# A change to a kernel

A Trainium2 kernel in Tile. Each change is traced through the code before it is run; then its result is given, and at the end why.

## The inputs

The reference program's inputs, by name, type and shape:

~~~text
L0_attn_a_x: float32 [2, 1024, 512]
L0_attn_a_w_in: float32 [2560, 512]
L0_attn_a_w_out: float32 [512, 512]
L0_attn_b_Wq1: float32 [512, 512]
L0_attn_b_Wq2: float32 [512, 512]
L0_attn_b_Wk: float32 [512, 512]
L0_attn_b_Wv: float32 [512, 512]
L0_attn_b_Wlam: float32 [512, 16]
L0_attn_b_Wo: float32 [512, 512]
L0_ffn_w_gate_up: float32 [4096, 512]
L0_ffn_w_proj: float32 [512, 2048]
~~~

## The kernel

This version passes the check below. Parts that the changes do not touch are left out, as marked.

~~~python
import math
from contextlib import ExitStack
import concourse.bass as bass
import concourse.tile as tile
from concourse import mybir
from concourse.bass import ts
from concourse.masks import make_identity
from concourse._compat import with_exitstack
F32 = mybir.dt.float32
F32R = mybir.dt.float32r
BF = mybir.dt.bfloat16
AF = mybir.ActivationFunctionType
ALU = mybir.AluOpType
AX = mybir.AxisListType
P = 128
D = 512
NKC = D // P
NT = 2048
NTT = NT // P
SEQ = 1024
BLK = 512
TPB = BLK // P
NBLK = NT // BLK
HD = 32
CHUNK = 64
CPB = BLK // CHUNK
FF = 2048
NF = FF // P
LN_EPS = 1e-5
RMS_EPS = 1.1920928955078125e-07
A_MIN, A_MAX = 0.6, 0.9995
PREFIX_MIN = 1e-6
TERNARY_CUT = 0.501953125
SCALE_MIN = 1e-8
MASKED = -1e30
# ... lines 36 to 51 left out
):
    nc = tc.nc
    const = ctx.enter_context(tc.tile_pool(name="const", bufs=1))
    xpool = ctx.enter_context(tc.tile_pool(name="xres", bufs=1))
    ps_pools = []
    def open_psum(s, name):
        ps_pools.append((
            s.enter_context(tc.tile_pool(name=f"ps_big_{name}", bufs=2, space=bass.MemoryType.PSUM)),
            s.enter_context(tc.tile_pool(name=f"ps_bank_{name}", bufs=4, space=bass.MemoryType.PSUM)),
        ))
    def big(name):
        return ps_pools[-1][0].tile([P, 2, BLK], F32, tag="big", name=name)
    def bank(name):
        return ps_pools[-1][1].tile([P, BLK], F32, tag="bank", name=name)
    xres = [xpool.tile([P, D], F32, tag=f"x{i}", name=f"x{i}") for i in range(NTT)]
    def load_x(lo, hi):
        for i in range(lo, hi):
            nc.sync.dma_start(out=xres[i], in_=x[ts(i, P), :])
    load_x(0, TPB)
    ident = const.tile([P, P], F32, name="ident")
    make_identity(nc, ident)
    ident16 = const.tile([P, P], BF, name="ident16")
    make_identity(nc, ident16)
    groupmean = const.tile([P, P], BF, name="groupmean")
# ... lines 76 to 78 left out
    ffmean = const.tile([P, 1], F32, name="ffmean")
    nc.vector.memset(ffmean, 1.0 / FF)
    two = const.tile([P, 1], F32, name="two")
    nc.vector.memset(two, 2.0)
    ln_eps = const.tile([P, 1], F32, name="ln_eps")
    nc.vector.memset(ln_eps, LN_EPS)
    rms_eps = const.tile([P, 1], F32, name="rms_eps")
    nc.vector.memset(rms_eps, RMS_EPS)
    def layernorm_stats(pool, tiles, name):
        n = len(tiles)
        mv = pool.tile([P, n, 2], F32, tag="ln_mv", name=f"mv_{name}")
        for j, i in enumerate(tiles):
            st = pool.tile([P, 6], F32, tag="ln_st", name=f"st_{name}_{j}")
            nc.vector.bn_stats(st, xres[i])
            nc.vector.bn_aggr(mv[:, j, :], st)
        rstd = pool.tile([P, n], F32, tag="ln_rstd", name=f"rstd_{name}")
        nc.scalar.activation(rstd, mv[:, :, 1], AF.Sqrt, bias=ln_eps)
        nc.vector.reciprocal(rstd, rstd)
        return mv, rstd
    def normal_transposed(pool, i, j, mv, rstd, name, psum=bank):
        xn = pool.tile([P, D], F32, tag="xn", name=f"xn_{name}")
        nc.vector.tensor_scalar(
            xn, xres[i], mv[:, j, 0:1], rstd[:, j : j + 1], ALU.subtract, ALU.mult
        )
        pt = psum(f"xnt_{name}")
        for c in range(NKC):
            nc.tensor.transpose(pt[:, ts(c, P)], xn[:, ts(c, P)], ident)
        return pt.rearrange("p (c t) -> p c t", c=NKC)
    with ExitStack() as s:
        open_psum(s, "a")
        wa = s.enter_context(tc.tile_pool(name="wa", bufs=1))
        ap_ = s.enter_context(tc.tile_pool(name="a_act", bufs=2))
        w_sec = []
        for i in range(5):
            w = wa.tile([P, NKC, D], F32, tag=f"w_in{i}", name=f"w_in{i}")
# ... lines 114 to 119 left out
        w_out = wa.tile([P, NKC, D], F32, name="w_out")
        nc.sync.dma_start(out=w_out, in_=w_out_t.rearrange("(c p) n -> p c n", p=P))
        load_x(2 * TPB, NTT)
        headmean = wa.tile([P, NKC, 16], F32, name="headmean")
        nc.gpsimd.memset(headmean, 1.0 / HD)
        for base, sign in ((0, 1), (HD - 1, -1)):
# ... lines 126 to 129 left out
        headrow = wa.tile([16, NKC, P], F32, name="headrow")
        nc.gpsimd.memset(headrow, 1.0)
        for base, sign in ((0, 1), (HD - 1, -1)):
# ... lines 133 to 136 left out
        goes_on = wa.tile([P, BLK], F32, name="goes_on")
# ... lines 138 to 140 left out
        for i in range(2):
            z = wa.tile([P, BLK], F32, name=f"a_start{i}")
            nc.gpsimd.memset(z, 0.0)
            a_start.append(z)
        def a_input(t):
            tiles = range(t * TPB, (t + 1) * TPB)
            mv, rstd = layernorm_stats(ap_, tiles, f"a{t}")
            xt = ap_.tile([P, NKC, BLK], F32, tag="xt", name=f"a_xt{t}")
            for j, i in enumerate(tiles):
                pt = normal_transposed(ap_, i, j, mv, rstd, f"a{i}")
                nc.scalar.copy(xt[:, :, ts(j, P)], pt)
            return xt
        def project(po, w, c, xt):
            for k in range(NKC):
                nc.tensor.matmul(
                    po, w[:, k, ts(c, P)], xt[:, k, :], start=(k == 0), stop=(k == NKC - 1)
                )
        before = [None] * NKC
        xt = a_input(0)
        for t in range(NBLK):
            q = ap_.tile([P, NKC, BLK], F32, tag="q", name=f"q{t}", bufs=1)
            pss = bank(f"pss{t}")
            for c in range(NKC):
# ... lines 164 to 166 left out
                sq = ap_.tile([P, BLK], F32, tag="sq", name=f"sq{t}_{c}")
# ... lines 168 to 171 left out
            rq = ap_.tile([16, BLK], F32, tag="rq", name=f"rq{t}")
            nc.scalar.activation(rq, pss[:16, :], AF.Sqrt, bias=rms_eps[:16])
            nc.vector.reciprocal(rq, rq)
            yt = ap_.tile([P, NKC, BLK], F32, tag="yt", name=f"yt{t}", bufs=1)
            for c in range(NKC):
# ... lines 177 to 182 left out
                u = ap_.tile([P, BLK], F32, tag="u", name=f"u{n}")
                nc.scalar.activation(u, kv[:, 0, :], AF.Tanh)
                v = ap_.tile([P, BLK], F32, tag="v", name=f"v{n}")
                nc.scalar.copy(v, kv[:, 1, :])
                a = ap_.tile([P, BLK], F32, tag="a", name=f"a{n}")
                nc.scalar.activation(a, ag[:, 0, :], AF.Sigmoid, bias=two)
                gate = ap_.tile([P, BLK], F32, tag="gate", name=f"gate{n}")
# ... lines 190 to 195 left out
                prefix = ap_.tile([P, BLK], F32, tag="prefix", name=f"prefix{n}")
                nc.vector.tensor_tensor_scan(prefix, a, start, 0.0, ALU.mult, ALU.add)
                inv = ap_.tile([P, BLK], F32, tag="inv", name=f"inv{n}")
# ... lines 199 to 201 left out
                acc = ap_.tile([P, BLK], F32, tag="acc", name=f"acc{n}")
                nc.vector.tensor_tensor_scan(acc, goes_on, u, 0.0, ALU.mult, ALU.add)
                state = ap_.tile([P, CPB + 1], F32, tag=f"state{c}", name=f"state{n}")
# ... lines 205 to 226 left out
                qn = ap_.tile([P, BLK], F32, tag="qn", name=f"qn{n}")
# ... lines 228 to 243 left out
    kept = ctx.enter_context(tc.tile_pool(name="kept", bufs=1, space=bass.MemoryType.DRAM))
    w_kept = [kept.tile([P, 3, D], F32R, tag=f"wk{f}", name=f"w_kept{f}") for f in range(NF)]
    def ternary(pool, dst, src, name):
        w32 = pool.tile([P, D], F32, tag="w32", name=f"w32_{name}", bufs=3)
        nc.sync.dma_start(out=w32, in_=src)
        w16 = pool.tile([P, D], BF, tag="w16", name=f"w16_{name}")
        nc.scalar.copy(w16, w32)
        mag = pool.tile([P, D], BF, tag="mag", name=f"mag_{name}")
        nc.scalar.activation(mag, w32, AF.Abs)
        sign = pool.tile([P, D], BF, tag="sign", name=f"sign_{name}")
# ... lines 254 to 256 left out
        scale = pool.tile([P, D], BF, tag="scale", name=f"scale_{name}")
        nc.vector.tensor_scalar(scale, pm, SCALE_MIN, None, ALU.max)
        q = pool.tile([P, D], BF, tag="q", name=f"q_{name}")
# ... lines 260 to 263 left out
        wq = pool.tile([P, D], BF, tag="wq", name=f"wq_{name}")
        nc.gpsimd.tensor_add(wq, q, w16)
        nc.scalar.copy(dst, wq)
    def ternary_chunk(pool, f, w):
        for e, src in enumerate((
            w_gu[f].rearrange("p c n -> p (c n)"),
            w_gu[NF + f].rearrange("p c n -> p (c n)"),
            w_pt[ts(f, P), :],
        )):
            ternary(pool, w[:, e, :], src, f"{'gud'[e]}{f}")
        nc.sync.dma_start(out=w_kept[f].bitcast(F32), in_=w.bitcast(F32))
    rings = []
    def ring(name):
        return rings[-1].tile([P, BLK], F32, tag="ring", name=name)
    def feed_forward(which, with_quant, store):
        with ExitStack() as s:
            wqp = s.enter_context(tc.tile_pool(name=f"wq{which}", bufs=1))
            ws = [wqp.tile([P, 3, D], F32R, tag=f"w{f}", name=f"w{which}_{f}") for f in range(NF)]
            fp = s.enter_context(tc.tile_pool(name=f"ff{which}", bufs=2))
            rings.append(
                s.enter_context(
                    tc.tile_pool(name=f"ff_ring{which}", bufs=4, space=bass.MemoryType.PSUM)
                )
            )
            ps_out = s.enter_context(
                tc.tile_pool(name=f"ff_out{which}", bufs=1, space=bass.MemoryType.PSUM)
            )
            def ff_input(t):
                tiles = range(t * TPB, (t + 1) * TPB)
                mv, rstd = layernorm_stats(fp, tiles, f"f{which}_{t}")
                xs = fp.tile([P, 2, NKC, BLK], F32R, tag="xs", name=f"xs{which}_{t}")
                for j, i in enumerate(tiles):
                    n = f"f{which}_{i}"
                    pt = normal_transposed(fp, i, j, mv, rstd, n, ring)
                    hi, lo = (xs[:, e, :, ts(j, P)] for e in range(2))
                    nc.scalar.copy(hi, pt)
                    nc.vector.tensor_sub(lo, pt, hi.bitcast(F32))
                return xs
            def gate_up(t, f, xs, ssq):
# ... lines 303 to 311 left out
                h = fp.tile([P, BLK], F32, tag="h", name=f"h{n}")
                nc.scalar.activation(h, pg, AF.Silu)
                nc.vector.tensor_mul(h, h, pu)
                hp = fp.tile([P, 2, BLK], F32R, tag="hs", name=f"hs{n}", bufs=3)
# ... lines 316 to 319 left out
                else:
                    sq = fp.tile([P, BLK], F32, tag="sq", name=f"sq{n}")
# ... lines 322 to 324 left out
            def down(f, hp, po):
                for j in range(TPB):
                    for e in range(2):
                        nc.tensor.matmul(
                            po[j], hp[:, e, ts(j, P)], ws[f][:, 2, :],
                            start=(f == 0 and e == 0), stop=(f == NF - 1 and e == 1),
                        )
            def finish_block(t, ssq, po):
# ... lines 333 to 337 left out
                inv = fp.tile([P, TPB], F32, tag="inv", name=f"inv{which}_{t}")
# ... lines 339 to 354 left out
            def down_one():
                t, f, hp, po, ssq = waiting.pop(0)
                down(f, hp, po)
                if f == NF - 1:
                    finish_block(t, ssq, po)
            for t in range(NBLK):
                ssq = fp.tile([P, BLK], F32, tag="ssq", name=f"ssq{which}_{t}")
                po = [
                    ps_out.tile([P, BLK], F32, tag=f"out{j}", name=f"f_out{which}_{t}_{j}")
# ... lines 364 to 379 left out
    NQ = SEQ // P
    NG = 4
    NH = 16
    QB = BLK // P
    HV = HD + 1
    with ExitStack() as s:
        b1 = s.enter_context(tc.tile_pool(name="b_one", bufs=1))
        b2 = s.enter_context(tc.tile_pool(name="b_two", bufs=2))
        ps_ring = s.enter_context(
            tc.tile_pool(name="b_ring", bufs=3, space=bass.MemoryType.PSUM)
        )
        ps_y = s.enter_context(tc.tile_pool(name="b_y", bufs=2, space=bass.MemoryType.PSUM))
        kd = s.enter_context(tc.tile_pool(name="b_dram", bufs=2, space=bass.MemoryType.DRAM))
        def banks(name, dtype=F32):
            return ps_ring.tile(
                [P, 2, BLK if dtype == F32 else 2 * BLK], dtype, tag="ring", name=name
            )
        causal = b1.tile([P, P], F32, name="causal")
# ... lines 398 to 402 left out
        ones = b1.tile([P, P], BF, name="ones")
        nc.gpsimd.memset(ones, 1.0)
        head_of = b1.tile([32 + NH, NKC, P], F32, name="head_of")
        nc.gpsimd.memset(head_of, 0.0)
        for base in (0, 32):
# ... lines 408 to 411 left out
        rows_of = [slice(0, NH), slice(32, 32 + NH)]
        maxima = []
        for i in range(4):
            m = b1.tile([P, QB, P], BF, name=f"maxima{i}")
            nc.gpsimd.memset(m, 0.0)
            maxima.append(m)
        w_l = b1.tile([P, NKC, NH], F32, name="w_l")
        nc.sync.dma_start(out=w_l, in_=wlam.rearrange("(c p) n -> p c n", p=P))
        val = b1.tile([P, NQ, NH, HV], F32, name="val")
        nc.gpsimd.memset(val[:, :, :, HD:HV], 1.0)
        pairs = [
# ... lines 423 to 425 left out
        xts, scratch, stacks, nmax, lams, totals, shares = {}, {}, {}, {}, {}, {}, {}
        def load_weights(b, g):
            w = b2.tile([P, NKC, D], F32, tag="w", name=f"w_qk{b}_{g}")
            src = wq1 if g < 2 else wq2
            nc.sync.dma_start(
                out=w[:, :, 0:256],
                in_=src[:, ts(g % 2, 256)].rearrange("(c p) n -> p c n", p=P),
            )
            nc.sync.dma_start(
                out=w[:, :, 256:384], in_=wk[:, ts(g, P)].rearrange("(c p) n -> p c n", p=P)
            )
            return w
        def normalise(b):
            tiles = range(b * NQ, (b + 1) * NQ)
            mv, rstd = layernorm_stats(b2, tiles, f"b{b}")
            xt = b1.tile([P, NKC, SEQ], F32, tag="xt", name=f"b_xt{b}")
            for j, i in enumerate(tiles):
                pt = normal_transposed(
                    b2, i, j, mv, rstd, f"b{i}", lambda n: banks(n)[:, 0, :]
                )
                nc.scalar.copy(xt[:, :, ts(j, P)], pt)
            xts[b] = xt
        def values(b, w_v):
            xt = xts[b]
            for j in range(NQ):
                pv = banks(f"pv{b}_{j}")[:, 0, :]
                for k in range(NKC):
                    nc.tensor.matmul(
                        pv, xt[:, k, ts(j, P)], w_v[:, k, :], start=(k == 0), stop=(k == NKC - 1)
                    )
                nc.vector.tensor_copy(
                    val[:, j, :, 0:HD], pv.rearrange("p (h d) -> p h d", d=HD)
                )
        def load_values(b):
            w_v = b2.tile([P, NKC, D], F32, tag="w", name=f"w_v{b}")
            nc.sync.dma_start(out=w_v, in_=wv.rearrange("(c p) n -> p c n", p=P))
            return w_v
        def lambdas(b):
            po = banks(f"pl{b}")
            for e in range(2):
                for k in range(NKC):
                    nc.tensor.matmul(
                        po[rows_of[1], e, :], w_l[:, k, :], xts[b][:, k, ts(e, BLK)],
                        start=(k == 0), stop=(k == NKC - 1),
                    )
            lam = b1.tile([32 + NH, SEQ], F32, tag="lam", name=f"lam{b}")
            nc.scalar.activation(
                lam[rows_of[1]], po[rows_of[1]].rearrange("p e n -> p (e n)"), AF.Sigmoid
            )
            lams[b] = lam
        def project(b, g, kind, w):
            n = f"{b}_{g}_{kind}"
            po = banks(f"pq{n}")
            for e in range(2):
                for k in range(NKC):
                    nc.tensor.matmul(
                        po[:, e, :], w[:, k, ts(kind, P)], xts[b][:, k, ts(e, BLK)],
                        start=(k == 0), stop=(k == NKC - 1),
                    )
            po = po.rearrange("p e n -> p (e n)")
            parts = b2.tile([P, 2, SEQ], F32R, tag="parts", name=f"parts{n}", bufs=1)
            hi, lo = parts[:, 0, :], parts[:, 1, :]
            if kind == 2:
                nc.scalar.copy(hi, po)
                nc.vector.tensor_sub(lo, po, hi.bitcast(F32))
            else:
                scale = 1.0 / math.sqrt(HD)
                nc.scalar.mul(hi, po, scale)
                nc.vector.scalar_tensor_tensor(
                    lo, po, scale, hi.bitcast(F32), ALU.mult, ALU.subtract
                )
            sc = kd.tile([4, 2, HD, SEQ], F32, tag=f"sc{kind}", name=f"sc{n}")
            for e in range(2):
                for i in range(4):
                    nc.sync.dma_start(
                        out=sc[i, e], in_=parts[ts(i, HD), e, :].bitcast(F32)
                    )
            scratch[b, g, kind] = sc
        def load_stack(b, g, kind, i):
            n = f"{b}_{g}_{kind}_{i}"
            sc = scratch[b, g, kind]
            if kind == 2:
                st = b2.tile([P, SEQ], F32R, tag="ks", name=f"ks{n}", bufs=4)
                for r in range(4):
                    nc.sync.dma_start(out=st[ts(r, HD)].bitcast(F32), in_=sc[i, r // 2])
            else:
                st = b2.tile([P, SEQ], F32R, tag="qs", name=f"qs{n}", bufs=6)
                for r in range(2):
                    nc.sync.dma_start(
                        out=st[ts(r, 2 * HD)].bitcast(F32),
                        in_=sc[i].rearrange("e d n -> (e d) n"),
                    )
            stacks[b, g, kind, i] = st
        def load_stacks(pair):
            b, g, p, par = pair
            for e in range(2):
                if par == 0:
                    load_stack(b, g, 2, 2 * p + e)
                load_stack(b, g, par, 2 * p + e)
        def operands(pair, e):
            b, g, p, par = pair
            i = 2 * p + e
            return stacks[b, g, 2, i], stacks[b, g, par, i], 4 * g + i
        def name(pair):
            return "_".join(map(str, pair))
        def maximum_unit(pair, u):
            if u == 0:
                nmax[pair] = b2.tile([P, NQ, 2], F32, tag="nmax", name=f"nmax{name(pair)}")
            jobs = [(j, None) for j in range(QB)]
            jobs += [(j, e) for j in range(QB, NQ) for e in range(2)]
            j, which = jobs[u]
            po = banks(f"s{name(pair)}_{u}")
            nk = (j + 1) * P
            for e in (0, 1) if which is None else (which,):
                ks, qs, _ = operands(pair, e)
                for lo in range(0, nk, BLK):
                    hi = min(nk, lo + BLK)
                    dst = po[:, e if which is None else lo // BLK, 0 : hi - lo]
                    nc.tensor.matmul(dst, qs[:, ts(j, P)], ks[:, lo:hi], start=True, stop=True)
            if which is None:
                diagonal = po[:, :, ts(j, P)]
                nc.vector.tensor_tensor(
                    diagonal, diagonal, causal.unsqueeze(1).to_broadcast([P, 2, P]), ALU.add
                )
                nc.vector.tensor_reduce(
                    nmax[pair][:, j, :], po[:, :, :nk], AX.X, ALU.max, negate=True
                )
            else:
                diagonal = po[:, 1, nk - BLK - P : nk - BLK]
                nc.vector.tensor_add(diagonal, diagonal, causal)
                nc.vector.tensor_reduce(
                    nmax[pair][:, j, which : which + 1],
                    po.rearrange("p e n -> p (e n)")[:, :nk], AX.X, ALU.max, negate=True,
                )
        turned = {}
        n_maxima = [0]
        def split_maxima(pair, half):
            m = maxima[n_maxima[0] % 4]
            n_maxima[0] += 1
            src = nmax[pair][:, ts(half, QB), :]
            part = m.rearrange("p j (e r) -> p j e r", r=HD)[:, :, 0:2, 0:3]
            rest = b2.tile([P, QB, 2], F32, tag="mrest", name=f"mrest{name(pair)}_{half}")
            nc.gpsimd.tensor_copy(part[:, :, :, 0], src)
            nc.gpsimd.tensor_sub(rest, src, part[:, :, :, 0])
            nc.gpsimd.tensor_copy(part[:, :, :, 1], rest)
            nc.gpsimd.tensor_sub(part[:, :, :, 2], rest, part[:, :, :, 1])
            turned[pair, half] = m
        def turn_maxima(pair, half):
            m = turned[pair, half]
            po = banks(f"mt{name(pair)}_{half}", BF)[:, 0, 0:BLK]
            for j in range(QB):
                nc.tensor.transpose(po[:, ts(j, P)], m[:, j, :], ident16)
            mt = b2.tile([P, BLK], BF, tag="mt", name=f"mt_s{name(pair)}_{half}", bufs=4)
            nc.vector.tensor_copy(mt, po)
            turned[pair, half] = mt
        units = [(qb, kb) for qb in range(2) for kb in range((qb + 1) * QB)]
        outs = {}
        def weights_unit(pair, u):
            qb, kb = units[u]
            lo = max(0, kb - qb * QB) * P
            nq = BLK - lo
            q0 = qb * BLK + lo
            po = banks(f"t{name(pair)}_{u}")
            diagonal = kb >= qb * QB
            for e in range(2):
                ks, qs, _ = operands(pair, e)
                nc.tensor.matmul(
                    po[:, e, :nq], ks[:, ts(kb, P)], qs[:, q0 : q0 + nq], start=True, stop=False
                )
            for e in range(2):
                parts = slice(HD * e, HD * e + 3)
                nc.tensor.matmul(
                    po[:, e, :nq], ones[parts], turned[pair, qb][parts, lo:],
                    start=False, stop=True,
                )
            pr = b2.tile([P, 2, BLK], F32, tag="pr", name=f"pr{name(pair)}_{u}", bufs=4)
            nc.scalar.activation(pr[:, :, :nq], po[:, :, :nq], AF.Exp)
            if diagonal:
                nc.gpsimd.affine_select(
                    out=pr[:, :, :P], in_=pr[:, :, :P], compare_op=ALU.is_ge, fill=0.0, base=0,
                    pattern=[[0, 2], [1, P]], channel_multiplier=-1,
                )
            return pr
        def weigh(pair, u, pr):
            b, g, p, par = pair
            qb, kb = units[u]
            lo = max(0, kb - qb * QB) * P
            if kb == 0:
                outs[pair] = ps_y.tile([P, BLK], F32, tag="y", name=f"y{name(pair)}_{qb}")
            y = outs[pair]
            last = kb == (qb + 1) * QB - 1
            for e in range(2):
                h = operands(pair, e)[2]
                nc.tensor.matmul(
                    y[64 * e : 64 * e + HV, lo:], val[:, kb, h, :], pr[:, e, : BLK - lo],
                    start=(kb == 0), stop=last,
                )
            if not last:
                return
            ys = b2.tile([P, BLK], F32, tag="ys", name=f"ys{name(pair)}_{qb}")
            c = g % 2
            if par == 0 and p == 0 and g % 2 == 0 and qb == 0:
                if g == 0:
                    totals[b] = b1.tile([32 + NH, SEQ], F32, tag="tot", name=f"tot{b}")
                    nc.gpsimd.memset(totals[b], 1.0)
                shares[b, g // 2] = b1.tile(
                    [P, NKC, SEQ], F32, tag=f"share{g // 2}", name=f"share{b}_{g // 2}"
                )
            for e in range(2):
                i = 2 * p + e
                rows = slice(64 * e, 64 * e + HV)
                nc.scalar.copy(ys[rows], y[rows])
                nc.sync.dma_start(
                    out=shares[b, g // 2][ts(i, HD), 2 * c + par, ts(qb, BLK)],
                    in_=ys[64 * e : 64 * e + HD],
                )
                h = 8 * c + 2 * i + par
                nc.sync.dma_start(
                    out=totals[b][32 * (g // 2) + h : 32 * (g // 2) + h + 1, ts(qb, BLK)],
                    in_=ys[64 * e + HD : 64 * e + HV],
                )
        def divide(b):
            for e in range(2):
                part = totals[b][:, ts(e, BLK)]
                nc.vector.reciprocal(part, part)
            part = totals[b][rows_of[1]]
            nc.vector.tensor_mul(part, part, lams[b][rows_of[1]])
        def combine(b, c, e):
            r = banks(f"r{b}_{c}_{e}")
            for half in range(2):
                nc.tensor.matmul(
                    r[:, half, :], head_of[rows_of[half], c, :],
                    totals[b][rows_of[half], ts(e, BLK)],
                    start=True, stop=True,
                )
            y1, y2 = (shares[b, half][:, c, ts(e, BLK)] for half in range(2))
            nc.vector.tensor_mul(y1, y1, r[:, 0, :])
            nc.vector.tensor_mul(y2, y2, r[:, 1, :])
            nc.gpsimd.tensor_sub(y1, y1, y2)
        def load_out(b):
            w_o = b2.tile([P, NKC, D], F32, tag="w", name=f"w_o{b}")
            nc.sync.dma_start(out=w_o, in_=wo.rearrange("(c p) n -> p c n", p=P))
            return w_o
        def project_out(b, j, w_o):
            po = banks(f"b_out{b}_{j}")[:, 0, :]
            for k in range(NKC):
                nc.tensor.matmul(
                    po, shares[b, 0][:, k, ts(j, P)], w_o[:, k, :],
                    start=(k == 0), stop=(k == NKC - 1),
                )
            xi = xres[b * NQ + j]
            nc.vector.tensor_add(xi, xi, po)
        def maxima_of(pair):
            for u in range(12):
                maximum_unit(pair, u)
                if u == 3:
                    split_maxima(pair, 0)
                if u == 11:
                    split_maxima(pair, 1)
        beside = {}
        def at(n, step, f, *args):
            beside.setdefault((n, step), []).append((f, args))
        held = {}
        def hold(key, f, *args):
            held[key] = f(*args)
        for n, pair in enumerate(pairs):
            b, g, p, par = pair
            following = pairs[n + 1] if n + 1 < len(pairs) else None
            if following:
                for u in range(12):
                    at(n, u, maximum_unit, following, u)
                at(n, 3, split_maxima, following, 0)
                at(n, 5, turn_maxima, following, 0)
                at(n, 11, split_maxima, following, 1)
                at(n + 1, 1, turn_maxima, following, 1)
            if n + 2 < len(pairs):
                at(n, 2, load_stacks, pairs[n + 2])
            nb, ng = divmod(4 * b + g + 1, NG)
            if p == 0 and nb < NT // SEQ:
                if par == 0:
                    at(n, 0, lambda nb=nb, ng=ng: hold(("w", nb, ng), load_weights, nb, ng))
                    for t, kind in ((5, 2), (9, 0)):
                        at(n, t, lambda nb=nb, ng=ng, k=kind: project(nb, ng, k, held["w", nb, ng]))
                else:
                    at(n, 5, lambda nb=nb, ng=ng: project(nb, ng, 1, held["w", nb, ng]))
            if g == 2 and p == 1 and par == 0 and b + 1 < NT // SEQ:
                at(n, 0, normalise, b + 1)
            if g == 3 and p == 1 and b + 1 < NT // SEQ:
                if par == 0:
                    at(n, 0, lambda b=b: hold(("v", b + 1), load_values, b + 1))
                else:
                    at(n + 1, 0, lambda b=b: values(b + 1, held["v", b + 1]))
                    at(n + 1, 1, lambda b=b: hold(("o", b), load_out, b))
                    at(n + 1, 2, lambda b=b: divide(b))
                    at(n + 1, 3, lambda b=b: lambdas(b + 1))
                    for c in range(NKC):
                        for e in range(2):
                            at(n + 1, 4 + 2 * c + e, combine, b, c, e)
                    for j in range(NQ):
                        at(n + 2, j, lambda b=b, j=j: project_out(b, j, held["o", b]))
        normalise(0)
        w0, wv0 = load_weights(0, 0), load_values(0)
        for kind in (2, 0, 1):
            project(0, 0, kind, w0)
# ... lines 730 to 733 left out
        maxima_of(pairs[0])
        turn_maxima(pairs[0], 0)
        turn_maxima(pairs[0], 1)
        waiting = []
        for n, pair in enumerate(pairs):
            for u in range(12):
                pr = weights_unit(pair, u)
                if n and u == 0 and pairs[n][0] != pairs[n - 1][0]:
                    while waiting:
                        weigh(*waiting.pop(0))
                for f, args in beside.get((n, u), ()):
                    f(*args)
                waiting.append((pair, u, pr))
                if len(waiting) > 3:
                    weigh(*waiting.pop(0))
                    weigh(*waiting.pop(0))
        while waiting:
            weigh(*waiting.pop(0))
# ... lines 752 to 759 left out
_INS = [
# ... lines 761 to 774 left out
):
# ... lines 776 to 780 left out
    def by_parity(w):
        w = _np.asarray(w).reshape(D, 2, 4, 2, HD)
        return w.transpose(0, 1, 3, 2, 4).reshape(D, D)
# ... lines 784 to 797 left out
    arrays, args = {}, []
    for name, a in zip(_INS, given):
        a = _np.ascontiguousarray(a)
        arrays[f"in_{name}_dram"] = a
        args.append(
            nc.dram_tensor(
# ... lines 804 to 806 left out
    args.append(nc.dram_tensor("out_dram", (NT, D), F32, kind="ExternalOutput").ap())
# ... lines 808 to 812 left out
~~~

## The check

Each version is built for the chip and then run in the instruction-level simulator with its race detector on. The run must end, and the outputs must be finite and agree with the reference within bounds. A version can fail by a data race, a semaphore race, a deadlock, NaN or inf, wrong values, a read of memory that it has not written, or a refusal by the build. The simulator fills memory that was never written with NaN and refuses most reads of bytes that still belong to an earlier tile. Tile gives a tile its slot at its first write; tiles of one tag take their slots in the order in which the code first writes them, while other ready work may be reordered; a deadlock over slots is found when the kernel is built.

## Change 1, to the kernel above

~~~diff
--- before.py
+++ after.py
@@ -386,13 +386,13 @@
         b1 = s.enter_context(tc.tile_pool(name="b_one", bufs=1))
         b2 = s.enter_context(tc.tile_pool(name="b_two", bufs=2))
         ps_ring = s.enter_context(
-            tc.tile_pool(name="b_ring", bufs=3, space=bass.MemoryType.PSUM)
+            tc.tile_pool(name="b_ring", bufs=7, space=bass.MemoryType.PSUM)
         )
-        ps_y = s.enter_context(tc.tile_pool(name="b_y", bufs=2, space=bass.MemoryType.PSUM))
+        ps_y = s.enter_context(tc.tile_pool(name="b_y", bufs=1, space=bass.MemoryType.PSUM))
         kd = s.enter_context(tc.tile_pool(name="b_dram", bufs=2, space=bass.MemoryType.DRAM))
-        def banks(name, dtype=F32):
+        def ring_bank(name, dtype=F32):
             return ps_ring.tile(
-                [P, 2, BLK if dtype == F32 else 2 * BLK], dtype, tag="ring", name=name
+                [P, BLK if dtype == F32 else 2 * BLK], dtype, tag="ring", name=name
             )
         causal = b1.tile([P, P], F32, name="causal")
         nc.gpsimd.memset(causal, 0.0)
@@ -417,13 +417,14 @@
             maxima.append(m)
         w_l = b1.tile([P, NKC, NH], F32, name="w_l")
         nc.sync.dma_start(out=w_l, in_=wlam.rearrange("(c p) n -> p c n", p=P))
-        val = b1.tile([P, NQ, NH, HV], F32, name="val")
+        val = b1.tile([P, NQ, NH + 1, HV], F32, name="val")
         nc.gpsimd.memset(val[:, :, :, HD:HV], 1.0)
+        nc.gpsimd.memset(val[:, :, NH, 0:HD], 0.0)
         pairs = [
             (b, g, p, par)
             for b in range(NT // SEQ) for g in range(NG) for p in range(2) for par in range(2)
         ]
-        xts, scratch, stacks, nmax, lams, totals, shares = {}, {}, {}, {}, {}, {}, {}
+        stats, xts, scratch, stacks, nmax, lams, totals, shares = {}, {}, {}, {}, {}, {}, {}, {}
         def load_weights(b, g):
             w = b2.tile([P, NKC, D], F32, tag="w", name=f"w_qk{b}_{g}")
             src = wq1 if g < 2 else wq2
@@ -435,55 +436,48 @@
                 out=w[:, :, 256:384], in_=wk[:, ts(g, P)].rearrange("(c p) n -> p c n", p=P)
             )
             return w
-        def normalise(b):
-            tiles = range(b * NQ, (b + 1) * NQ)
-            mv, rstd = layernorm_stats(b2, tiles, f"b{b}")
-            xt = b1.tile([P, NKC, SEQ], F32, tag="xt", name=f"b_xt{b}")
-            for j, i in enumerate(tiles):
-                pt = normal_transposed(
-                    b2, i, j, mv, rstd, f"b{i}", lambda n: banks(n)[:, 0, :]
-                )
-                nc.scalar.copy(xt[:, :, ts(j, P)], pt)
-            xts[b] = xt
+        def normal_stats(b):
+            stats[b] = layernorm_stats(b2, range(b * NQ, (b + 1) * NQ), f"b{b}")
+            xts[b] = b1.tile([P, NKC, SEQ], F32, tag="xt", name=f"b_xt{b}")
+        def normalise(b, j):
+            i = b * NQ + j
+            pt = normal_transposed(b2, i, j, *stats[b], f"b{i}", ring_bank)
+            nc.scalar.copy(xts[b][:, :, ts(j, P)], pt)
         def values(b, w_v):
             xt = xts[b]
             for j in range(NQ):
-                pv = banks(f"pv{b}_{j}")[:, 0, :]
+                pv = ring_bank(f"pv{b}_{j}")
                 for k in range(NKC):
                     nc.tensor.matmul(
                         pv, xt[:, k, ts(j, P)], w_v[:, k, :], start=(k == 0), stop=(k == NKC - 1)
                     )
                 nc.vector.tensor_copy(
-                    val[:, j, :, 0:HD], pv.rearrange("p (h d) -> p h d", d=HD)
+                    val[:, j, 0:NH, 0:HD], pv.rearrange("p (h d) -> p h d", d=HD)
                 )
         def load_values(b):
             w_v = b2.tile([P, NKC, D], F32, tag="w", name=f"w_v{b}")
             nc.sync.dma_start(out=w_v, in_=wv.rearrange("(c p) n -> p c n", p=P))
             return w_v
         def lambdas(b):
-            po = banks(f"pl{b}")
+            lam = b1.tile([32 + NH, SEQ], F32, tag="lam", name=f"lam{b}")
             for e in range(2):
+                po = ring_bank(f"pl{b}_{e}")
                 for k in range(NKC):
                     nc.tensor.matmul(
-                        po[rows_of[1], e, :], w_l[:, k, :], xts[b][:, k, ts(e, BLK)],
+                        po[rows_of[1]], w_l[:, k, :], xts[b][:, k, ts(e, BLK)],
                         start=(k == 0), stop=(k == NKC - 1),
                     )
-            lam = b1.tile([32 + NH, SEQ], F32, tag="lam", name=f"lam{b}")
-            nc.scalar.activation(
-                lam[rows_of[1]], po[rows_of[1]].rearrange("p e n -> p (e n)"), AF.Sigmoid
-            )
+                nc.scalar.activation(lam[rows_of[1], ts(e, BLK)], po[rows_of[1]], AF.Sigmoid)
             lams[b] = lam
-        def project(b, g, kind, w):
+        def project(b, g, kind, e, w):
             n = f"{b}_{g}_{kind}"
-            po = banks(f"pq{n}")
-            for e in range(2):
-                for k in range(NKC):
-                    nc.tensor.matmul(
-                        po[:, e, :], w[:, k, ts(kind, P)], xts[b][:, k, ts(e, BLK)],
-                        start=(k == 0), stop=(k == NKC - 1),
-                    )
-            po = po.rearrange("p e n -> p (e n)")
-            parts = b2.tile([P, 2, SEQ], F32R, tag="parts", name=f"parts{n}", bufs=1)
+            po = ring_bank(f"pq{n}_{e}")
+            for k in range(NKC):
+                nc.tensor.matmul(
+                    po, w[:, k, ts(kind, P)], xts[b][:, k, ts(e, BLK)],
+                    start=(k == 0), stop=(k == NKC - 1),
+                )
+            parts = b2.tile([P, 2, BLK], F32R, tag="parts", name=f"parts{n}_{e}")
             hi, lo = parts[:, 0, :], parts[:, 1, :]
             if kind == 2:
                 nc.scalar.copy(hi, po)
@@ -494,13 +488,14 @@
                 nc.vector.scalar_tensor_tensor(
                     lo, po, scale, hi.bitcast(F32), ALU.mult, ALU.subtract
                 )
-            sc = kd.tile([4, 2, HD, SEQ], F32, tag=f"sc{kind}", name=f"sc{n}")
-            for e in range(2):
+            if e == 0:
+                scratch[b, g, kind] = kd.tile([4, 2, HD, SEQ], F32, tag=f"sc{kind}", name=f"sc{n}")
+            sc = scratch[b, g, kind]
+            for r in range(2):
                 for i in range(4):
                     nc.sync.dma_start(
-                        out=sc[i, e], in_=parts[ts(i, HD), e, :].bitcast(F32)
-                    )
-            scratch[b, g, kind] = sc
+                        out=sc[i, r, :, ts(e, BLK)], in_=parts[ts(i, HD), r, :].bitcast(F32)
+                    )
         def load_stack(b, g, kind, i):
             n = f"{b}_{g}_{kind}_{i}"
             sc = scratch[b, g, kind]
@@ -528,51 +523,55 @@
             return stacks[b, g, 2, i], stacks[b, g, par, i], 4 * g + i
         def name(pair):
             return "_".join(map(str, pair))
-        def maximum_unit(pair, u):
-            if u == 0:
-                nmax[pair] = b2.tile([P, NQ, 2], F32, tag="nmax", name=f"nmax{name(pair)}")
-            jobs = [(j, None) for j in range(QB)]
-            jobs += [(j, e) for j in range(QB, NQ) for e in range(2)]
-            j, which = jobs[u]
-            po = banks(f"s{name(pair)}_{u}")
-            nk = (j + 1) * P
-            for e in (0, 1) if which is None else (which,):
-                ks, qs, _ = operands(pair, e)
-                for lo in range(0, nk, BLK):
-                    hi = min(nk, lo + BLK)
-                    dst = po[:, e if which is None else lo // BLK, 0 : hi - lo]
-                    nc.tensor.matmul(dst, qs[:, ts(j, P)], ks[:, lo:hi], start=True, stop=True)
-            if which is None:
-                diagonal = po[:, :, ts(j, P)]
-                nc.vector.tensor_tensor(
-                    diagonal, diagonal, causal.unsqueeze(1).to_broadcast([P, 2, P]), ALU.add
-                )
+        max_banks = [
+            [(0, 0, 128, (0, 1)), (1, 0, 256, (0, 1)), (2, 0, 384, (0,)), (2, 0, 384, (1,))],
+            [(j, 0, 512, (e,)) for j in (3, 4) for e in range(2)],
+            [(4, 512, 128, (0, 1)), (5, 0, 512, (0,)), (5, 0, 512, (1,))],
+            [(5, 512, 256, (0, 1)), (6, 0, 512, (0,)), (6, 0, 512, (1,))],
+            [(6, 512, 384, (0,)), (6, 512, 384, (1,)), (7, 0, 512, (0,))],
+            [(7, 0, 512, (1,)), (7, 512, 512, (0,)), (7, 512, 512, (1,))],
+        ]
+        def maxima_step(pair, step):
+            if step == 0:
+                nmax[pair] = b2.tile([P, 2, NQ, 2], F32, tag="nmax", name=f"nmax{name(pair)}")
+            for i, (j, first, nk, heads) in enumerate(max_banks[step]):
+                po = ring_bank(f"s{name(pair)}_{step}_{i}")[:, : len(heads) * nk]
+                po = po.rearrange("p (e n) -> p e n", n=nk)
+                for x, e in enumerate(heads):
+                    ks, qs, _ = operands(pair, e)
+                    nc.tensor.matmul(
+                        po[:, x, :], qs[:, ts(j, P)], ks[:, first : first + nk],
+                        start=True, stop=True,
+                    )
+                if first + nk == (j + 1) * P:
+                    diagonal = po[:, :, nk - P :]
+                    nc.vector.tensor_tensor(
+                        diagonal, diagonal,
+                        causal.unsqueeze(1).to_broadcast([P, len(heads), P]), ALU.add,
+                    )
                 nc.vector.tensor_reduce(
-                    nmax[pair][:, j, :], po[:, :, :nk], AX.X, ALU.max, negate=True
-                )
-            else:
-                diagonal = po[:, 1, nk - BLK - P : nk - BLK]
-                nc.vector.tensor_add(diagonal, diagonal, causal)
-                nc.vector.tensor_reduce(
-                    nmax[pair][:, j, which : which + 1],
-                    po.rearrange("p e n -> p (e n)")[:, :nk], AX.X, ALU.max, negate=True,
+                    nmax[pair][:, first // BLK, j, heads[0] : heads[-1] + 1], po,
+                    AX.X, ALU.max, negate=True,
                 )
         turned = {}
         n_maxima = [0]
         def split_maxima(pair, half):
             m = maxima[n_maxima[0] % 4]
             n_maxima[0] += 1
-            src = nmax[pair][:, ts(half, QB), :]
-            part = m.rearrange("p j (e r) -> p j e r", r=HD)[:, :, 0:2, 0:3]
+            src = nmax[pair][:, 0, ts(half, QB), :]
+            if half:
+                nc.vector.tensor_tensor(src, src, nmax[pair][:, 1, ts(half, QB), :], ALU.min)
+            part = m.rearrange("p j (d e r) -> p j d e r", d=2, e=2)
             rest = b2.tile([P, QB, 2], F32, tag="mrest", name=f"mrest{name(pair)}_{half}")
-            nc.gpsimd.tensor_copy(part[:, :, :, 0], src)
-            nc.gpsimd.tensor_sub(rest, src, part[:, :, :, 0])
-            nc.gpsimd.tensor_copy(part[:, :, :, 1], rest)
-            nc.gpsimd.tensor_sub(part[:, :, :, 2], rest, part[:, :, :, 1])
+            nc.gpsimd.tensor_copy(part[:, :, 0, :, 0], src)
+            nc.gpsimd.tensor_sub(rest, src, part[:, :, 0, :, 0])
+            nc.gpsimd.tensor_copy(part[:, :, 0, :, 1], rest)
+            nc.gpsimd.tensor_sub(part[:, :, 0, :, 2], rest, part[:, :, 0, :, 1])
+            nc.gpsimd.tensor_copy(part[:, :, 1, :, 0:3], part[:, :, 0, :, 0:3])
             turned[pair, half] = m
         def turn_maxima(pair, half):
             m = turned[pair, half]
-            po = banks(f"mt{name(pair)}_{half}", BF)[:, 0, 0:BLK]
+            po = ring_bank(f"mt{name(pair)}_{half}", BF)[:, 0:BLK]
             for j in range(QB):
                 nc.tensor.transpose(po[:, ts(j, P)], m[:, j, :], ident16)
             mt = b2.tile([P, BLK], BF, tag="mt", name=f"mt_s{name(pair)}_{half}", bufs=4)
@@ -580,32 +579,40 @@
             turned[pair, half] = mt
         units = [(qb, kb) for qb in range(2) for kb in range((qb + 1) * QB)]
         outs = {}
-        def weights_unit(pair, u):
-            qb, kb = units[u]
-            lo = max(0, kb - qb * QB) * P
-            nq = BLK - lo
-            q0 = qb * BLK + lo
-            po = banks(f"t{name(pair)}_{u}")
-            diagonal = kb >= qb * QB
-            for e in range(2):
-                ks, qs, _ = operands(pair, e)
-                nc.tensor.matmul(
-                    po[:, e, :nq], ks[:, ts(kb, P)], qs[:, q0 : q0 + nq], start=True, stop=False
-                )
-            for e in range(2):
-                parts = slice(HD * e, HD * e + 3)
-                nc.tensor.matmul(
-                    po[:, e, :nq], ones[parts], turned[pair, qb][parts, lo:],
-                    start=False, stop=True,
-                )
-            pr = b2.tile([P, 2, BLK], F32, tag="pr", name=f"pr{name(pair)}_{u}", bufs=4)
-            nc.scalar.activation(pr[:, :, :nq], po[:, :, :nq], AF.Exp)
-            if diagonal:
-                nc.gpsimd.affine_select(
-                    out=pr[:, :, :P], in_=pr[:, :, :P], compare_op=ALU.is_ge, fill=0.0, base=0,
-                    pattern=[[0, 2], [1, P]], channel_multiplier=-1,
-                )
-            return pr
+        def weights_step(pair, step):
+            made, banks = [], {}
+            for u in (2 * step, 2 * step + 1):
+                qb, kb = units[u]
+                lo = max(0, kb - qb * QB) * P
+                made.append((u, kb, lo, BLK - lo, kb >= qb * QB))
+            for u, kb, lo, nq, _ in made:
+                for e in range(2):
+                    ks, qs, _ = operands(pair, e)
+                    banks[u, e] = ring_bank(f"t{name(pair)}_{u}_{e}")
+                    q0 = (qb + 1) * BLK - nq
+                    nc.tensor.matmul(
+                        banks[u, e][:, :nq], ks[:, ts(kb, P)], qs[:, q0 : q0 + nq],
+                        start=True, stop=False,
+                    )
+            for i, (u, kb, lo, nq, _) in enumerate(made):
+                for e in range(2):
+                    rows = slice(64 * i + 32 * e, 64 * i + 32 * e + 3)
+                    nc.tensor.matmul(
+                        banks[u, e][:, :nq], ones[rows], turned[pair, qb][rows, lo:],
+                        start=False, stop=True,
+                    )
+            steps = []
+            for u, kb, lo, nq, diagonal in made:
+                pr = b2.tile([P, 2, BLK], F32, tag="pr", name=f"pr{name(pair)}_{u}", bufs=4)
+                for e in range(2):
+                    nc.scalar.activation(pr[:, e, :nq], banks[u, e][:, :nq], AF.Exp)
+                if diagonal:
+                    nc.gpsimd.affine_select(
+                        out=pr[:, :, :P], in_=pr[:, :, :P], compare_op=ALU.is_ge, fill=0.0,
+                        base=0, pattern=[[0, 2], [1, P]], channel_multiplier=-1,
+                    )
+                steps.append((pair, u, pr))
+            return steps
         def weigh(pair, u, pr):
             b, g, p, par = pair
             qb, kb = units[u]
@@ -617,7 +624,9 @@
             for e in range(2):
                 h = operands(pair, e)[2]
                 nc.tensor.matmul(
-                    y[64 * e : 64 * e + HV, lo:], val[:, kb, h, :], pr[:, e, : BLK - lo],
+                    y[64 * e : 64 * e + 64, lo:],
+                    val[:, kb].rearrange("p h d -> p (h d)")[:, HV * h : HV * h + 64],
+                    pr[:, e, : BLK - lo],
                     start=(kb == 0), stop=last,
                 )
             if not last:
@@ -631,10 +640,9 @@
                 shares[b, g // 2] = b1.tile(
                     [P, NKC, SEQ], F32, tag=f"share{g // 2}", name=f"share{b}_{g // 2}"
                 )
+            nc.scalar.copy(ys, y)
             for e in range(2):
                 i = 2 * p + e
-                rows = slice(64 * e, 64 * e + HV)
-                nc.scalar.copy(ys[rows], y[rows])
                 nc.sync.dma_start(
                     out=shares[b, g // 2][ts(i, HD), 2 * c + par, ts(qb, BLK)],
                     in_=ys[64 * e : 64 * e + HD],
@@ -651,23 +659,21 @@
             part = totals[b][rows_of[1]]
             nc.vector.tensor_mul(part, part, lams[b][rows_of[1]])
         def combine(b, c, e):
-            r = banks(f"r{b}_{c}_{e}")
-            for half in range(2):
+            y1, y2 = (shares[b, half][:, c, ts(e, BLK)] for half in range(2))
+            for half, y in enumerate((y1, y2)):
+                r = ring_bank(f"r{b}_{c}_{e}_{half}")
                 nc.tensor.matmul(
-                    r[:, half, :], head_of[rows_of[half], c, :],
-                    totals[b][rows_of[half], ts(e, BLK)],
+                    r, head_of[rows_of[half], c, :], totals[b][rows_of[half], ts(e, BLK)],
                     start=True, stop=True,
                 )
-            y1, y2 = (shares[b, half][:, c, ts(e, BLK)] for half in range(2))
-            nc.vector.tensor_mul(y1, y1, r[:, 0, :])
-            nc.vector.tensor_mul(y2, y2, r[:, 1, :])
+                nc.vector.tensor_mul(y, y, r)
             nc.gpsimd.tensor_sub(y1, y1, y2)
         def load_out(b):
             w_o = b2.tile([P, NKC, D], F32, tag="w", name=f"w_o{b}")
             nc.sync.dma_start(out=w_o, in_=wo.rearrange("(c p) n -> p c n", p=P))
             return w_o
         def project_out(b, j, w_o):
-            po = banks(f"b_out{b}_{j}")[:, 0, :]
+            po = ring_bank(f"b_out{b}_{j}")
             for k in range(NKC):
                 nc.tensor.matmul(
                     po, shares[b, 0][:, k, ts(j, P)], w_o[:, k, :],
@@ -675,13 +681,7 @@
                 )
             xi = xres[b * NQ + j]
             nc.vector.tensor_add(xi, xi, po)
-        def maxima_of(pair):
-            for u in range(12):
-                maximum_unit(pair, u)
-                if u == 3:
-                    split_maxima(pair, 0)
-                if u == 11:
-                    split_maxima(pair, 1)
+        STEPS = len(max_banks)
         beside = {}
         def at(n, step, f, *args):
             beside.setdefault((n, step), []).append((f, args))
@@ -692,63 +692,75 @@
             b, g, p, par = pair
             following = pairs[n + 1] if n + 1 < len(pairs) else None
             if following:
-                for u in range(12):
-                    at(n, u, maximum_unit, following, u)
-                at(n, 3, split_maxima, following, 0)
-                at(n, 5, turn_maxima, following, 0)
-                at(n, 11, split_maxima, following, 1)
+                at(n, 2, split_maxima, following, 0)
+                at(n, 3, turn_maxima, following, 0)
+                at(n + 1, 0, split_maxima, following, 1)
                 at(n + 1, 1, turn_maxima, following, 1)
             if n + 2 < len(pairs):
-                at(n, 2, load_stacks, pairs[n + 2])
+                at(n, 1, load_stacks, pairs[n + 2])
             nb, ng = divmod(4 * b + g + 1, NG)
             if p == 0 and nb < NT // SEQ:
+                def part(kind, e, nb=nb, ng=ng):
+                    return lambda: project(nb, ng, kind, e, held["w", nb, ng])
                 if par == 0:
                     at(n, 0, lambda nb=nb, ng=ng: hold(("w", nb, ng), load_weights, nb, ng))
-                    for t, kind in ((5, 2), (9, 0)):
-                        at(n, t, lambda nb=nb, ng=ng, k=kind: project(nb, ng, k, held["w", nb, ng]))
+                    for t, kind, e in ((1, 2, 0), (2, 2, 1), (4, 0, 0), (5, 0, 1)):
+                        at(n, t, part(kind, e))
                 else:
-                    at(n, 5, lambda nb=nb, ng=ng: project(nb, ng, 1, held["w", nb, ng]))
-            if g == 2 and p == 1 and par == 0 and b + 1 < NT // SEQ:
-                at(n, 0, normalise, b + 1)
+                    for t, e in ((2, 0), (4, 1)):
+                        at(n, t, part(1, e))
+            if g == 2 and p == 1 and b + 1 < NT // SEQ:
+                if par == 0:
+                    at(n, 0, normal_stats, b + 1)
+                for t in range(4):
+                    at(n, 1 + t, normalise, b + 1, 4 * par + t)
             if g == 3 and p == 1 and b + 1 < NT // SEQ:
                 if par == 0:
                     at(n, 0, lambda b=b: hold(("v", b + 1), load_values, b + 1))
                 else:
                     at(n + 1, 0, lambda b=b: values(b + 1, held["v", b + 1]))
-                    at(n + 1, 1, lambda b=b: hold(("o", b), load_out, b))
-                    at(n + 1, 2, lambda b=b: divide(b))
-                    at(n + 1, 3, lambda b=b: lambdas(b + 1))
+                    at(n + 1, 0, lambda b=b: hold(("o", b), load_out, b))
+                    at(n + 1, 1, lambda b=b: divide(b))
+                    at(n + 1, 1, lambda b=b: lambdas(b + 1))
                     for c in range(NKC):
                         for e in range(2):
-                            at(n + 1, 4 + 2 * c + e, combine, b, c, e)
+                            at(n + 1, 2 + c, combine, b, c, e)
                     for j in range(NQ):
-                        at(n + 2, j, lambda b=b, j=j: project_out(b, j, held["o", b]))
-        normalise(0)
+                        at(n + 2, j // 2, lambda b=b, j=j: project_out(b, j, held["o", b]))
+        normal_stats(0)
         w0, wv0 = load_weights(0, 0), load_values(0)
+        for j in range(NQ):
+            normalise(0, j)
         for kind in (2, 0, 1):
-            project(0, 0, kind, w0)
+            for e in range(2):
+                project(0, 0, kind, e, w0)
         load_stacks(pairs[0])
         load_stacks(pairs[1])
         values(0, wv0)
         lambdas(0)
-        maxima_of(pairs[0])
+        for step in range(STEPS):
+            maxima_step(pairs[0], step)
+            if step == 1:
+                split_maxima(pairs[0], 0)
+        split_maxima(pairs[0], 1)
         turn_maxima(pairs[0], 0)
         turn_maxima(pairs[0], 1)
+        ordered = ExitStack()
+        ordered.enter_context(tc.manual_schedule(engines={mybir.EngineType.PE}))
         waiting = []
         for n, pair in enumerate(pairs):
-            for u in range(12):
-                pr = weights_unit(pair, u)
-                if n and u == 0 and pairs[n][0] != pairs[n - 1][0]:
-                    while waiting:
-                        weigh(*waiting.pop(0))
-                for f, args in beside.get((n, u), ()):
+            for step in range(STEPS):
+                made = weights_step(pair, step)
+                for w in waiting:
+                    weigh(*w)
+                waiting = made
+                for f, args in beside.get((n, step), ()):
                     f(*args)
-                waiting.append((pair, u, pr))
-                if len(waiting) > 3:
-                    weigh(*waiting.pop(0))
-                    weigh(*waiting.pop(0))
-        while waiting:
-            weigh(*waiting.pop(0))
+                if n + 1 < len(pairs):
+                    maxima_step(pairs[n + 1], step)
+        for w in waiting:
+            weigh(*w)
+        ordered.close()
         w_o = load_out(1)
         divide(1)
         for e in range(2):
~~~

### Trace

1. The hunks in order.
 - `b_ring` goes from 3 two-bank tiles to `bufs=7` one-bank tiles; `b_y` goes from 2 to 1.
 - `val` gains head row `NH`, with a zero memset.
 - `normalise` is split per tile; `values` and `lambdas` use single banks.
 - `project` works per half, with `parts` now `[P, 2, BLK]`; DRAM `sc` is written by halves.
 - Maxima are repacked by `max_banks`; `nmax` is `[P, 2, NQ, 2]`.
 - `split_maxima` fills four 32-column groups.
 - `weights_step` does two units over four banks with row groups 0/32/64/96.
 - `weigh` uses 64 columns of `val` and makes a single copy `ys`.
 - `combine` and `project_out` use single banks.
 - The `at(...)` schedule has six steps per pair, and `tc.manual_schedule(engines={mybir.EngineType.PE})` covers the main loop.

2. PSUM: 7 ring banks of 2 KiB plus one `y` bank make 8. The BF tile is 1024 × 2 bytes = 2 KiB. It fits exactly.

3. Does `max_banks` cover every score? Rows 0–3 have `first=0` and width (j+1)·128, which meets the diagonal test `first + nk == (j + 1) * P`. Rows 4–7 have 0..511 without a diagonal, and then 512 plus 128, 256, 384 or 512 with it. `nmax[:, 1, 0:4]` stays unwritten, but the read is `nmax[pair][:, 1, ts(half, QB), :]` under `if half:`, so only rows 4–7 are read. The values are negated, so `ALU.min` combines them correctly.

4. Are the split maxima in time? Half 0 needs rows 0–3, made in steps 0 and 1, and is split at step 2. Half 1 is split at step 0 of the next pair and turned at step 1; units 4 and 5 (qb=1) first use it at step 2. The columns 64d+32e+r become rows 64i+32e, which matches `rows`.

5. `weights_step` uses `qb` left over from its first loop. Units 0–3 are qb 0 and 4–11 are qb 1, so no step mixes them; `(qb + 1) * BLK - nq` equals `qb*BLK + lo`. Each bank receives one K=128 matmul and one 3-row matmul, so the four row groups write four different banks. The Trainium skill's page on PSUM warns of different row tiles in one bank; the separate `banks[u, e]` keep the four groups apart.

6. `val` slices: for h=15 the columns are 495..558 of 561. Columns 528..558 lie in row `NH`, zeroed by the new memset. Other heads' extra 31 columns are the next head's values, written by `values`. With 64 rows per head all 128 rows of `y` are written, so `nc.scalar.copy(ys, y)` reads only written data. That closes the NaN question.

7. `xts[1]` reuses the single `xt` slot at pair 10, step 1; the last reader of `xts[0]` is `project` for (0,3) kind 1 at pair 9, step 4. `w` tiles at pair 16, step 0 come in the order `values(1)` read, then `w_o0`, then `w_qk1_1`, so two slots suffice. `ks` and `qs` loads at step 1 follow all reads of pair n-1. `pr` has four slots, and each step's two need the weighing of two steps back, which is earlier on PE.

8. Can the batch change starve a slot, now that `y` has one buffer and PE is held to code order? Pair 16 is (1,0,0,0). Its units 2 and 3 are weighed at step 2. There `last` holds and `shares[1, 0]` is made with tag `share0` in `b1`, which has `bufs=1`. Its first writes are the DMAs `out=shares[b, g // 2][...]` from `ys`. The slot still belongs to `shares[0, 0]`.

9. When does `shares[0, 0]` end? `combine(0, c, e)` is placed by n=15 at pair 16, steps 2–5. `project_out` reads `shares[b, 0][:, k, ts(j, P)]` at `at(n + 2, j // 2, ...)`, which is pair 17, steps 0–3. Its last reads, j=6 and 7, are PE matmuls in the `beside` list of pair 17, step 3. Therefore the DMAs out of `ys(16, qb 0)` cannot start until those matmuls are done.

10. `ys` has two slots from `b2`. The tiles are: `ys(16,0)` at pair 16, step 2, slot A, held by the blocked DMAs; `ys(16,1)`, whose unit 11 is weighed at pair 17, step 0, slot B, held likewise by its own DMAs into `shares[1, 0]`; `ys(17,0)`, whose units 2 and 3 are weighed at pair 17, step 2, and which needs one of the two slots. So `nc.scalar.copy(ys, y)` for pair 17, qb 0 waits for the DMAs of step 9.

11. `y` now has one slot. `y(17,0)` stays held until that copy. At pair 17, step 3 the loop writes `weights_step`, then `weigh` of units 4 and 5. Unit 4 has `kb == 0`, so it creates `y(17,1)`, whose first matmul needs the only `y` slot. Only after this does the loop run `for f, args in beside.get((n, step), ())`, with `project_out` j=6 and 7.

12. Does anything let PE pass over the blocked matmul? The loop is inside `ordered.enter_context(tc.manual_schedule(engines={mybir.EngineType.PE}))`, which by its name and arguments keeps PE in written order until `ordered.close()`. The cycle is: unit 4's matmul waits for the `y` slot, which waits for the copy to `ys`, which waits for slot A's DMAs, which wait for `shares[0, 0]` to be released, which waits for `project_out` 6 and 7, queued behind unit 4's matmul. The old version had a second `y` slot and a free order on PE, either of which breaks this ring.

13. Could the scratch or `totals` loosen it? `totals[1]` waits only for `combine` at pair 16, step 5, which is earlier on PE. That does not free slot A, since the share DMAs also read `ys(16,0)`. The cycle stands. The left-out lines among 126–140 and 398–425 set constants and `pairs`; the diff prints `pairs` in full.

14. Forecast: the arithmetic and coverage close, and the slot cycle at pair 17, step 3 depends on no timing. The build's scheduling should find no way on and report a deadlock. The remaining doubt is the exact force of `manual_schedule`, which only its name shows.

Verdict before the run: it deadlocks (chance of passing: 9 in 100).

### Result

The version deadlocked.

~~~text
DeadlockException: Deadlock detected!
Tile w_qk1_2_11575 (needed by I-11576, InstDMACopy from kernel.py::431) is waiting for a slot of tag 'w' of pool 'b_two' (bufs=2); all of that tag's slots are held by w_o0_10272, w_qk1_1_10274.
Tile share1_0_10416 (needed by I-10418, InstDMACopy from kernel.py::646) is waiting for a slot of tag 'share0' of pool 'b_one' (bufs=1); all of that tag's slots are held by share0_0_5539.
Tile ks1_1_2_0_11088 (needed by I-11089, InstDMACopy from kernel.py::505) is waiting for a slot of tag 'ks' of pool 'b_two' (bufs=4); all of that tag's slots are held by ks1_0_2_0_9737, ks1_0_2_1_9745, ks1_0_2_2_10344, ks1_0_2_3_10352.
Tile qs1_1_0_0_11093 (needed by I-11094, InstDMACopy from kernel.py::509) is waiting for a slot of tag 'qs' of pool 'b_two' (bufs=6); all of that tag's slots are held by qs1_0_0_2_10349, qs1_0_0_3_10357, qs1_0_1_0_10011, qs1_0_1_1_10014, qs1_0_1_2_10767, qs1_0_1_3_10770.
Tile ys1_0_0_1_0_10809 (needed by I-10810, InstTensorCopy from kernel.py::643) is waiting for a slot of tag 'ys' of pool 'b_two' (bufs=2); all of that tag's slots are held by ys1_0_0_0_0_10413, ys1_0_0_0_1_10679.
Tile y1_0_0_1_1_10879 (needed by I-10880, InstMatmult from kernel.py::626) is waiting for a slot of tag 'y' of pool 'b_y' (bufs=1); all of that tag's slots are held by y1_0_0_1_0_10743.
If the tiles on a line above must be live at the same time, raise bufs= for their tag or give some of them another tag.
  line 820, in kernel: with tile.TileContext(nc) as tc:
~~~

## Trying a fix

Steps 8 to 12 found this fault: `y1_0_0_1_1` waits for `y1_0_0_1_0`, whose copy waits for a `ys` slot. `ys1_0_0_0_0` is held by DMAs into `share1_0`, which waits for `share0_0`, still read by `project_out` at step 3. Those reads must precede unit 4's matmul.

~~~diff
--- before.py
+++ after.py
@@ -727,5 +727,5 @@
                             at(n + 1, 2 + c, combine, b, c, e)
                     for j in range(NQ):
-                        at(n + 2, j // 2, lambda b=b, j=j: project_out(b, j, held["o", b]))
+                        at(n + 2, j // 3, lambda b=b, j=j: project_out(b, j, held["o", b]))
         normal_stats(0)
         w0, wv0 = load_weights(0, 0), load_values(0)
~~~

With `j // 3`, the eight `project_out` calls fall in steps 0 to 2 of pair 17, all before unit 4's matmul at step 3. `share0_0` and then `ys1_0_0_0_0` can be released with PE in written order. No space is added; three ring tiles per step recycle after additions that need no later PE work. The waits on `w`, `ks` and `qs` look like consequences. A race or wrong value hidden by the deadlock remains the main risk. Chance of passing: 83 in 100.

The patched version passed the check.

The run confirms that the reads fit before unit 4's matmul; it was not on a chip. The patch cures the cycle and gives up the even spread of two `project_out` calls per step. "three ring tiles per step" is false for step 2, where `j // 3` leaves two. "must precede" holds while `ys` has two slots; by the code a third is another place to mend, not run.

## Why change 1 failed

The rule comes from the code and the message: on an engine held to written order, the last reader that frees a slot may not be written after an instruction that waits, directly or through other tags, for that release. Before change 1 these lines had two `y` slots and no fixed PE order. The message does not name the late readers; the code does, and the passing run, whose patch moved only `project_out` calls, the late ones among them, bears it out.

On a chip. The build stops while the instructions are being ordered, so no program exists and nothing reaches a chip.

The trace in hindsight. Steps 8 to 12 decided it, and the message names the tiles of their chain, both `ys` slots included. Steps 12 and 14 took the force of `manual_schedule` from its name; the deadlock, and a patched version that only moves `project_out` calls within that order, support it. Step 12's claim that a second `y` slot or a free PE order would break the ring was not run. Step 13 guessed at left-out lines, and nothing rested on them. The trace named no second fault, and none showed.

To carry over. When a change fixes one engine's order or cuts a pool's slots, follow the release of each reused slot to its last reader. If that reader is on an engine held to written order, check that it is not written after an instruction on that engine which waits, directly or through other tags, for the same release.
